# A change to a kernel

A Trainium2 kernel in Tile for eight cores. Each change is traced through the code before it is run; then its result is given, and at the end why.

## The inputs

From the reference program:

~~~python
kernel_name = 'mk_recurrent_d1_jaxref_r4_e6720c'
~~~

The reference program's inputs, by name, type and shape, before any split over the cores:

~~~text
L0_attn_x: bfloat16 [1, 2048, 512]
L0_attn_W_DQ: bfloat16 [128, 512]
L0_attn_W_UQ: bfloat16 [2048, 128]
L0_attn_W_QR: bfloat16 [1024, 128]
L0_attn_W_DKV: bfloat16 [128, 512]
L0_attn_W_UK: bfloat16 [2048, 128]
L0_attn_W_UV: bfloat16 [2048, 128]
L0_attn_W_KR: bfloat16 [64, 512]
L0_attn_W_O: bfloat16 [512, 2048]
L0_ffn_weight: bfloat16 [512, 512]
L0_ffn_lora_A: bfloat16 [8, 16, 512]
L0_ffn_lora_B: bfloat16 [8, 512, 16]
L0_ffn_router_w: bfloat16 [8, 512]
~~~

## The kernel

This version passes the check below.

~~~python
import math
import ml_dtypes
import numpy as np
import concourse.bass as bass
import concourse.tile as tile
from concourse import mybir
BF = mybir.dt.bfloat16
F32 = mybir.dt.float32
ALU = mybir.AluOpType
ACT = mybir.ActivationFunctionType
ENG = mybir.EngineType
GROUP = [list(range(8))]
D = 512
H = 16
NQ = 256
SCALE = 1.0 / math.sqrt(192.0)
CLIP = 80.0
PIECES = ((3, 0), (2, 0), (1, 0), (0, 1), (0, 0))
HI = math.exp(CLIP * SCALE)
LO = math.exp(-CLIP * SCALE)
def input_shard_spec():
    eight = ("core_a", "core_b", "hbm")
    return {
        "L0_attn_W_UQ": (eight, None),
        "L0_attn_W_UK": (eight, None),
        "L0_attn_W_QR": (eight, None),
        "L0_attn_W_UV": (eight, None),
        "L0_attn_W_O": (None, eight),
        "L0_ffn_weight": (eight, None),
    }
def _consts():
    bf = ml_dtypes.bfloat16
    ident = np.eye(128)
    p = np.zeros((64, 64))
    prot = np.zeros((64, 64))
    for j in range(32):
        p[2 * j, j] = 1
        p[2 * j + 1, 32 + j] = 1
        prot[2 * j + 1, j] = -1
        prot[2 * j, 32 + j] = 1
    perm2 = np.zeros((128, 256))
    for b in range(2):
        perm2[64 * b : 64 * b + 64, 64 * b : 64 * b + 64] = p
        perm2[64 * b : 64 * b + 64, 128 + 64 * b : 128 + 64 * b + 64] = prot
    permk = np.zeros((128, 128))
    permk[:64] = np.concatenate([p, prot], axis=1)
    fold = np.tile(np.eye(64), (2, 2))
    cb = np.concatenate([ident, perm2, permk, fold], axis=1).astype(bf)
    inv = 10000.0 ** (-np.arange(0, 64, 2, dtype=np.float32) / 64)
    f = inv[np.arange(128) % 32]
    cfk = np.zeros((8, 128, 256), np.float32)
    cfq = np.zeros((8, 128, 512), np.float32)
    cm = np.zeros((8, 128, 16), np.float32)
    for r in range(8):
        ang = (8 * np.arange(NQ) + r).astype(np.float32)[None, :] * f[:, None]
        cfq[r, :, :256] = np.cos(ang)
        cfq[r, :, 256:] = np.sin(ang)
        ang = (256 * r + np.arange(NQ)).astype(np.float32)[None, :] * f[:64, None]
        cfk[r] = np.concatenate([np.cos(ang), np.sin(ang)], axis=0)
        cm[r] = HI * ((8 * np.arange(16)[None, :] + r) >= np.arange(128)[:, None])
    return cb, cfk, cfq.astype(bf), cm.astype(bf)
def kernel(tc: tile.TileContext, ins: dict, outs: list) -> None:
    nc = tc.nc
    out = outs[0]
    a = {k.replace("L0_", ""): v[:] for k, v in ins.items()}
    cb_np, cfk_np, cfq_np, cm_np = _consts()
    cb_d = nc.inline_tensor(cb_np, name="cbt")
    cfk_d = nc.inline_tensor(cfk_np, name="cfkt")
    cfq_d = nc.inline_tensor(cfq_np, name="cfqt")
    cm_d = nc.inline_tensor(cm_np, name="cmt")
    pid = nc.sync.partition_id()
    with (
        tc.sbuf_pool(name="w", bufs=1) as w,
        tc.sbuf_pool(name="work", bufs=2) as wk,
        tc.psum_pool(name="ps", bufs=2) as ps,
    ):
        wall = w.tile([128, 8, 512], BF, name="wall")
        kc = w.tile([128, 8, NQ], BF, name="kc")
        kr = w.tile([128, 8, NQ], BF, name="kr")
        cn = w.tile([128, 8, NQ], BF, name="cn")
        wfall = w.tile([128, 8, 4, 64], BF, name="wfall")
        bm = w.tile([128, 8, 2, D], BF, name="bm")
        yall = [w.tile([128, 8, 256 if c else 128], BF, name=f"yall{c}{v}") for c, v in PIECES]
        with (
            tc.collective(
                replica_groups=GROUP,
                shared_outs=[t[:] for t in (wall, kc, kr, cn, wfall, bm, *yall)],
                sems=11,
            ) as cc,
            tc.manual_schedule(engines={ENG.PE, ENG.Activation, ENG.DVE, ENG.Pool, ENG.SP}),
        ):
            sems = iter(cc.sems)
            yall = dict(zip(PIECES, yall))
            body(tc, nc, cc, sems, a, out, w, wk, ps, pid,
                 (cb_d, cfk_d, cfq_d, cm_d), (wall, kc, kr, cn, wfall, bm, yall))
def body(tc, nc, cc, sems, a, out, w, wk, ps, pid, consts, shared):
    cb_d, cfk_d, cfq_d, cm_d = consts
    wall, kc, kr, cn, wfall, bm, yall = shared
    def send(dst, src, pattern):
        sem = next(sems)
        inc = cc.remote_dma_broadcast_einops(dst, src, remote_sem=sem, repeat=pattern)
        return lambda: cc.wait_inc(sem, inc, acquire=[dst])
    def load(eng, shape, name, src, dtype=BF):
        t = w.tile(shape, dtype, name=name)
        eng.dma_start(out=t[:], in_=src)
        return t
    def mine(src):
        return src[bass.ds(pid, 1)][0]
    heads = lambda ap: ap.rearrange("(h p) c -> p h c", p=128)
    x = a["attn_x"][0]
    cb = load(nc.scalar, [128, 640], "cb", cb_d[:])
    wdkv = load(nc.sync, [128, D], "wdkv", a["attn_W_DKV"])
    wkr = load(nc.scalar, [64, D], "wkr", a["attn_W_KR"])
    xk = w.tile([128, 2, D], BF, name="xk")
    xkv = x.rearrange("(r b p) d -> r b p d", b=2, r=8)
    for b in range(2):
        nc.sync.dma_start(out=xk[:, b, :], in_=xkv[bass.ds(pid, 1), b][0])
    wuk = load(nc.scalar, [128, 2, 128], "wuk", heads(a["attn_W_UK"]))
    xq = w.tile([128, 2, D], BF, name="xq")
    xqv = x.rearrange("(b p r) d -> r b p d", b=2, r=8)
    nc.sync.dma_start(out=xq[:, 1, :], in_=xqv[bass.ds(pid, 1), 1][0])
    wuq = load(nc.sync, [128, 2, 128], "wuq", heads(a["attn_W_UQ"]))
    wqr = load(nc.sync, [128, 128], "wqr", a["attn_W_QR"])
    cfk = load(nc.sync, [128, 256], "cfk", mine(cfk_d), F32)
    wdq = load(nc.sync, [128, D], "wdq", a["attn_W_DQ"])
    cfq = load(nc.sync, [128, 512], "cfq", mine(cfq_d))
    cm = load(nc.sync, [128, 16], "cm", mine(cm_d))
    nc.scalar.preload_act_table_set("natural_log_exp_and_others")
    ident = cb[:, 0:128]
    perm2 = cb[:, 128:384]
    permk = cb[0:64, 384:512]
    fold = cb[:, 512:640]
    ones = w.tile([128, 128], BF, name="ones")
    nc.gpsimd.memset(ones[:], 1.0)
    eps = w.tile([128, 1], F32, name="eps")
    nc.vector.memset(eps[:], 1e-5)
    def bank(dt=F32, tag="S"):
        return ps.tile([128, 512 if dt == F32 else 1024], dt, tag=tag, name=tag, bufs=dict(S=4, O=2, M=2)[tag])
    def small(dt=F32):
        return bank(dt)
    def misc(dt=F32):
        return bank(dt, "M")
    zero = w.tile([128, 256], BF, name="zero")
    nc.vector.memset(zero[:], 0.0)
    def warm(n):
        t = small()
        for _ in range(n):
            nc.tensor.matmul(t[:, 0:256], zero[:, 0:128], zero[:], start=True, stop=True)
    warm(12)
    flat = lambda t: t.rearrange("p a b -> p (a b)")
    wdkvT = w.tile([128, 4, 128], BF, name="wdkvT")
    t = small(BF)
    for k in range(4):
        nc.tensor.transpose(t[:, 128 * k : 128 * k + 128], wdkv[:, 128 * k : 128 * k + 128], ident)
    nc.scalar.copy(out=flat(wdkvT[:]), in_=t[:, 0:512])
    wkrT = w.tile([128, 4, 128], BF, name="wkrT")
    t = small()
    for k in range(4):
        nc.tensor.matmul(
            t[:, 128 * k : 128 * k + 128], wkr[:, 128 * k : 128 * k + 128], permk, start=True, stop=True
        )
    nc.scalar.copy(out=flat(wkrT[:]), in_=t[:])
    wme = w.tile([128, 512], BF, name="wme")
    twme = small()
    warm(6)
    for u in range(2):
        nc.tensor.matmul(
            twme[:, 128 * u : 128 * u + 128], wuq[:, u, :], wuk[:, u, :], start=True, stop=True
        )
    nc.tensor.matmul(twme[:, 256:512], wqr[:], perm2, start=True, stop=True)
    class Norm:
        def __init__(self, xt, name):
            self.x = xt
            self.st = w.tile([128, 2, 6], F32, name="st" + name)
            self.mv = w.tile([128, 2, 2], F32, name="mv" + name)
            self.rs = w.tile([128, 2], F32, name="rs" + name)
            self.xn = w.tile([128, 2, D], BF, name="xn" + name)
            self.xT = w.tile([128, 4, NQ], BF, name="xT" + name)
        def stats(self, b):
            nc.vector.bn_stats(out=self.st[:, b, :], in_=self.x[:, b, :])
        def aggr(self, *bs):
            for b in bs:
                nc.vector.bn_aggr(out=self.mv[:, b, :], in_=self.st[:, b, :])
        def rstd(self, bs):
            nc.scalar.activation(out=self.rs[:, bs], in_=self.mv[:, bs, 1], func=ACT.Ln, bias=eps[:])
            nc.scalar.activation(out=self.rs[:, bs], in_=self.rs[:, bs], func=ACT.Exp, scale=-0.5)
        def apply(self, *bs):
            for b in bs:
                nc.vector.tensor_scalar(
                    self.xn[:, b, :], self.x[:, b, :], self.mv[:, b, 0:1], self.rs[:, b : b + 1],
                    ALU.subtract, ALU.mult,
                )
        def transpose(self, b, copy, t):
            for k in range(4):
                nc.tensor.transpose(
                    t[:, 128 * k : 128 * k + 128], self.xn[:, b, 128 * k : 128 * k + 128], ident
                )
            copy(
                out=self.xT[:, :, 128 * b : 128 * b + 128],
                in_=t[:, 0:512].rearrange("p (a b) -> p a b", a=4),
            )
    nk, nq = Norm(xk, "k"), Norm(xq, "q")
    nk.stats(0)
    nk.stats(1)
    nk.aggr(0, 1)
    nk.rstd(slice(0, 2))
    nq.stats(1)
    nk.apply(0, 1)
    nq.aggr(1)
    nc.scalar.copy(out=wme[:], in_=twme[:])
    got_w = send(wall[:], wme[:], "R p f -> S p R f")
    warm(5)
    nk.transpose(0, nc.vector.tensor_copy, small(BF))
    nk.transpose(1, nc.scalar.copy, small(BF))
    nq.rstd(slice(1, 2))
    warm(4)
    kc_me = w.tile([128, NQ], BF, name="kc_me")
    kr_me = w.tile([128, NQ], BF, name="kr_me")
    cn_me = w.tile([128, NQ], BF, name="cn_me")
    t = small()
    for k in range(4):
        nc.tensor.matmul(t[:, 0:NQ], wkrT[:, k, :], nk.xT[:, k, :], start=k == 0, stop=k == 3)
    parts = wk.tile([128, NQ], BF, name="parts")
    nc.vector.tensor_tensor(parts[:], t[:, 0:NQ], cfk[:], ALU.mult)
    nq.apply(1)
    t = small()
    for k in range(4):
        nc.tensor.matmul(t[:, 0:NQ], wdkvT[:, k, :], nk.xT[:, k, :], start=k == 0, stop=k == 3)
    nc.scalar.copy(out=kc_me[:], in_=t[:, 0:NQ])
    got_kc = send(kc[:], kc_me[:], "R p f -> S p R f")
    t = small()
    nc.tensor.matmul(t[:, 0:NQ], fold, parts[:], start=True, stop=True)
    nc.scalar.copy(out=kr_me[:], in_=t[:, 0:NQ])
    got_kr = send(kr[:], kr_me[:], "R p f -> S p R f")
    first_late = cc.last_trigger
    t = small(BF)
    for b in range(2):
        nc.tensor.transpose(t[:, 128 * b : 128 * b + 128], kc_me[:, 128 * b : 128 * b + 128], ident)
    nc.scalar.copy(out=cn_me[:], in_=t[:, 0:256])
    got_cn = send(cn[:], cn_me[:], "R p f -> S p R f")
    def follow(dma):
        tc.add_manual_dep(
            dma.ins, first_late.ins.name,
            mybir.DependencyInfo(mybir.DependencyClass.Sync, mybir.DependencyReason.DATA),
            reason="after the keys",
        )
    follow(nc.sync.dma_start(out=xq[:, 0, :], in_=xqv[bass.ds(pid, 1), 0][0]))
    wf = w.tile([64, D], BF, name="wf")
    follow(nc.sync.dma_start(out=wf[:], in_=a["ffn_weight"]))
    la = load(nc.sync, [128, D], "la", a["ffn_lora_A"].rearrange("e r d -> (e r) d"))
    rw = load(nc.sync, [8, D], "rw", a["ffn_router_w"])
    wo = load(nc.sync, [128, 4, 256], "wo", a["attn_W_O"].rearrange("(t p) c -> p t c", p=128))
    wuv = load(nc.sync, [128, 2, 128], "wuv", heads(a["attn_W_UV"]))
    lb = w.tile([128, 4, 8, 16], BF, name="lb")
    for k in range(4):
        nc.sync.dma_start(
            out=lb[:, k],
            in_=a["ffn_lora_B"][:, 128 * k : 128 * k + 128, :].rearrange("e p r -> p e r"),
        )
    xe = w.tile([128, 4, 256], BF, name="xe")
    xev = x.rearrange("(c q r) (h e) -> r h q c e", c=4, r=8, h=2)
    for h in range(2):
        nc.sync.dma_start(out=xe[64 * h : 64 * h + 64], in_=xev[bass.ds(pid, 1), h][0])
    xs = w.tile([128, 2, 128], BF, name="xs")
    xsv = x[0:512].rearrange("(v q r) (h e) -> r h q v e", v=2, r=8, h=4)
    for h in range(4):
        nc.sync.dma_start(out=xs[32 * h : 32 * h + 32], in_=xsv[bass.ds(pid, 1), h][0])
    wdqT = w.tile([128, 4, 128], BF, name="wdqT")
    t = small(BF)
    for k in range(4):
        nc.tensor.transpose(t[:, 128 * k : 128 * k + 128], wdq[:, 128 * k : 128 * k + 128], ident)
    nc.scalar.copy(out=flat(wdqT[:]), in_=t[:, 0:512])
    nq.transpose(1, nc.vector.tensor_copy, small(BF))
    xqT = nq.xT
    cq = w.tile([128, NQ], BF, name="cq")
    def q_latent(b, t):
        for k in range(4):
            nc.tensor.matmul(
                t[:, 0:128], wdqT[:, k, :], xqT[:, k, 128 * b : 128 * b + 128], start=k == 0, stop=k == 3
            )
        nc.vector.tensor_copy(out=cq[:, 128 * b : 128 * b + 128], in_=t[:, 0:128])
    q_latent(1, small())
    got_w()
    qc = w.tile([128, H, NQ], BF, name="qc")
    qr = w.tile([128, 8, NQ], BF, name="qr")
    def q_content(c, g, tile_=misc):
        cols = slice(64 * c, 64 * c + 64)
        t = tile_()
        for u in range(8):
            nc.tensor.matmul(
                t[:, 64 * u : 64 * u + 64], wall[:, u, 128 * g : 128 * g + 128], cq[:, cols],
                start=True, stop=True,
            )
        yield
        (nc.vector.tensor_copy if g else nc.scalar.copy)(
            out=qc[:, 8 * g : 8 * g + 8, cols], in_=t[:].rearrange("p (h q) -> p h q", q=64)
        )
    def q_rope(c, g, tile_=misc):
        cols = slice(64 * c, 64 * c + 64)
        t = tile_()[:].rearrange("p (v u q) -> p v u q", v=2, u=4)
        for v in range(2):
            for u in range(4):
                nc.tensor.matmul(
                    t[:, v, u], wall[:, 4 * g + u, 256 + 128 * v : 384 + 128 * v], cq[:, cols],
                    start=True, stop=True,
                )
        yield
        parts = wk.tile([128, 2, 4, 64], BF, name="qparts")
        for v in range(2):
            nc.vector.tensor_tensor(
                parts[:, v], t[:, v],
                cfq[:, 256 * v + 64 * c : 256 * v + 64 * c + 64].unsqueeze(1).to_broadcast([128, 4, 64]),
                ALU.mult,
            )
        nc.vector.tensor_tensor(qr[:, 4 * g : 4 * g + 4, cols], parts[:, 0], parts[:, 1], ALU.add)
    def q_turn():
        nq.stats(0)
        nq.aggr(0)
        nq.rstd(slice(0, 1))
        yield
        nq.apply(0)
        yield
    def q_late():
        nq.transpose(0, nc.vector.tensor_copy, misc(BF))
        yield
    def q_late2():
        q_latent(0, misc())
        yield
    def run(*tasks):
        for t in tasks:
            next(t)
        for t in tasks:
            next(t, None)
    for g in range(2):
        run(q_content(3, g, small), q_rope(3, g, small))
    state = {}
    def share_ffn():
        wf_me = w.tile([128, 4, 64], BF, name="wf_me")
        t = misc(BF)
        for k in range(4):
            nc.tensor.transpose(
                t[:, 64 * k : 64 * k + 64], wf[:, 128 * k : 128 * k + 128], ident[0:64, 0:64]
            )
        yield
        nc.vector.tensor_copy(out=flat(wf_me[:]), in_=t[:, 0:256])
        state["wf"] = send(wfall[:], wf_me[:], "R p k f -> S p R k f")
    woT = w.tile([128, 2, D], BF, name="woT")
    b_me = w.tile([128, 2, D], BF, name="b_me")
    def turn_wo(u):
        t = misc(BF)
        for k in range(4):
            nc.tensor.transpose(t[:, 128 * k : 128 * k + 128], wo[:, k, 128 * u : 128 * u + 128], ident)
        yield
        nc.vector.tensor_copy(out=woT[:, u, :], in_=t[:, 0:512])
    def absorb_vo(u):
        t = misc()
        nc.tensor.matmul(t[:], wuv[:, u, :], woT[:, u, :], start=True, stop=True)
        yield
        nc.vector.tensor_copy(out=b_me[:, u, :], in_=t[:])
        if u == 1:
            state["bm"] = send(bm[:], b_me[:], "R p v f -> S p R v f")
    laT = w.tile([128, 4, 136], BF, name="laT")
    lbT = w.tile([128, D], BF, name="lbT")
    axT = w.tile([128, 2, 128], BF, name="axT")
    gate = w.tile([128, 4, 256], F32, name="gate")
    def turn_a():
        t = misc(BF)
        for k in range(4):
            nc.tensor.transpose(t[:, 136 * k : 136 * k + 128], la[:, 128 * k : 128 * k + 128], ident)
            nc.tensor.transpose(
                t[:, 136 * k + 128 : 136 * k + 136], rw[:, 128 * k : 128 * k + 128], ident[0:8, 0:8]
            )
        yield
        nc.vector.tensor_copy(out=flat(laT[:]), in_=t[:, 0:544])
    def turn_b():
        t = misc(BF)
        for u in range(4):
            nc.tensor.transpose(
                t[:, 128 * u : 128 * u + 128], lb[:, u].rearrange("p e r -> p (e r)"), ident
            )
        yield
        nc.vector.tensor_copy(out=lbT[:], in_=t[:, 0:512])
    ax = w.tile([128, 2, 8, 16], BF, name="ax")
    def route():
        t = misc()[:, 0:272].rearrange("p (b f) -> p b f", b=2)
        for b in range(2):
            for k in range(4):
                nc.tensor.matmul(
                    t[:, b], xqT[:, k, 128 * b : 128 * b + 128], laT[:, k, :], start=k == 0, stop=k == 3
                )
        yield
        lg = wk.tile([128, 2, 8], F32, name="lg")
        nc.vector.tensor_copy(out=lg[:], in_=t[:, :, 128:136])
        axu = wk.tile([128, 2, 128], F32, name="axu")
        nc.scalar.copy(out=axu[:], in_=t[:, :, 0:128])
        top = wk.tile([128, 2, 8], F32, name="top")
        for b in range(2):
            nc.vector.max(out=top[:, b], in_=lg[:, b])
        dl = wk.tile([128, 2, 8], F32, name="dl")
        nc.vector.tensor_tensor(dl[:], lg[:], top[:, :, 0:1].to_broadcast([128, 2, 8]), ALU.subtract)
        pr = wk.tile([128, 2, 8], F32, name="pr")
        nc.scalar.activation(out=pr[:], in_=dl[:], func=ACT.Exp)
        two = wk.tile([128, 2, 8], F32, name="two")
        nc.vector.memset(two[:, :, 2:8], -3.0e38)
        nc.vector.tensor_copy(out=two[:, :, 0:2], in_=top[:, :, 0:2])
        rest = wk.tile([128, 2, 8], F32, name="rest")
        for b in range(2):
            nc.vector.match_replace(
                out=rest[:, b], in_to_replace=two[:, b], in_values=lg[:, b], imm_value=-3.0e38
            )
        keep = wk.tile([128, 2, 8], F32, name="keep")
        nc.vector.tensor_tensor(keep[:], lg[:], rest[:], ALU.not_equal)
        yield
        wd = wk.tile([128, 2, 8], F32, name="wd")
        nc.vector.tensor_tensor(wd[:], pr[:], keep[:], ALU.mult)
        sm = wk.tile([128, 2], F32, name="sm")
        nc.vector.reduce_sum(out=sm[:], in_=wd[:], axis=mybir.AxisListType.X)
        rc = wk.tile([128, 2], F32, name="rc")
        nc.vector.reciprocal(out=rc[:], in_=sm[:])
        for b in range(2):
            nc.vector.tensor_scalar(wd[:, b], wd[:, b], rc[:, b : b + 1], 2.0, ALU.mult, ALU.mult)
        for b in range(2):
            nc.vector.tensor_tensor(
                ax[:, b], axu[:, b].rearrange("p (e r) -> p e r", e=8),
                wd[:, b].unsqueeze(2).to_broadcast([128, 8, 16]), ALU.mult,
            )
    def route_end():
        t = misc(BF)
        for b in range(2):
            nc.tensor.transpose(
                t[:, 128 * b : 128 * b + 128], ax[:, b].rearrange("p e r -> p (e r)"), ident
            )
        yield
        nc.vector.tensor_copy(out=flat(axT[:]), in_=t[:, 0:256])
    def gate_of(b):
        if b == 1:
            state["wf"]()
        z = misc()
        for u in range(2):
            c = 2 * b + u
            if c:
                groups = [[(slice(64 * c, 64 * c + 64), 256 * u, 256, 64 * h, h) for h in range(2)]]
            else:
                groups = [
                    [(slice(32 * v, 32 * v + 32), 128 * v, 128, 32 * h, h) for h in range(4)] for v in range(2)
                ]
            for parts, k in [(parts, k) for parts in groups for k in range(5)]:
                for q, col, n, p, h in parts:
                    o = z[p : p + q.stop - q.start, col : col + n]
                    if k < 4:
                        rhs = wfall[:, n // 64 * h : n // 64 * h + n // 64, k, :]
                        nc.tensor.matmul(o, xqT[:, k, q], rhs, start=k == 0, stop=False)
                    else:
                        nc.tensor.matmul(
                            o, axT[:, b, q.start - 128 * b : q.stop - 128 * b], lbT[:, n * h : n * h + n],
                            start=False, stop=True,
                        )
        yield
        zs = wk.tile([128, 512], F32, name="zs")
        zc = wk.tile([128, 512], F32, name="zc")
        nc.vector.tensor_copy(out=zs[:], in_=z[:])
        nc.gpsimd.tensor_scalar(zc[:], zs[:], -80.0, None, ALU.max)
        yield
        nc.scalar.activation(out=zc[:], in_=zc[:], func=ACT.Exp, scale=-1.0)
        nc.scalar.activation(out=zc[:], in_=zc[:], func=ACT.Ln, bias=1.0)
        yield
        nc.scalar.activation(out=zc[:], in_=zc[:], func=ACT.Exp, scale=-1.0)
        nc.gpsimd.tensor_tensor(
            gate[:, 2 * b : 2 * b + 2, :], zs[:].rearrange("p (a b) -> p a b", a=2),
            zc[:].rearrange("p (a b) -> p a b", a=2), ALU.mult,
        )
    lo, hi = slice(0, 64), slice(64, 128)
    def blk(tile_, j, rows):
        return tile_[rows, j // 2, 128 * (j % 2) : 128 * (j % 2) + 128]
    def width(c, j):
        return 64 - 16 * max(0, j - 4 * c)
    def scores(pair):
        tiles = []
        for c, j in pair:
            wd = width(c, j)
            q = slice(64 * c + 64 - wd, 64 * c + 64)
            s = [bank(), bank()]
            for g in range(2):
                nc.tensor.matmul(
                    s[g][:, 0 : 8 * wd], blk(kc, j, slice(0, 128)), qc[:, 8 * g : 8 * g + 8, q],
                    start=True, stop=False,
                )
            tiles.append((c, j, wd, q, s))
        for c, j, wd, q, s in tiles:
            for g, rows in enumerate((lo, hi)):
                nc.tensor.matmul(
                    s[g][:, 0 : 8 * wd], blk(kr, j, rows), qr[rows, :, q], start=False, stop=True
                )
        return tiles
    def exps(c, j, wd, q, s, between=None):
        pt = wk.tile([128, 1024], BF, name="pt", bufs=8)
        for g in range(2):
            nc.scalar.activation(
                out=pt[:, 8 * wd * g : 8 * wd * g + 8 * wd], in_=s[g][:, 0 : 8 * wd], func=ACT.Exp, scale=SCALE
            )
            if g == 0 and between:
                between()
        return pt
    def clip(p3, diagonal):
        if diagonal:
            nc.vector.scalar_tensor_tensor(
                out=p3[:, :, 0:16], in0=p3[:, :, 0:16], scalar=LO,
                in1=cm[:].unsqueeze(1).to_broadcast([128, p3.shape[1], 16]), op0=ALU.max, op1=ALU.min,
            )
            p3 = p3[:, :, 16:]
        if p3.shape[2]:
            nc.vector.tensor_scalar(p3, p3, HI, LO, ALU.min, ALU.max)
    def soft(c, j, wd, pt):
        p3 = pt[:, 0 : 16 * wd].rearrange("p (h q) -> p h q", h=H)
        clip(p3, j >= 4 * c)
        odd = j % 2
        key = ("acc", c, odd)
        if j < 2:
            state[key] = p3
        elif j < 4:
            first, state[key] = state[key], wk.tile([128, H, 64], BF, name=f"acc{odd}")
            (nc.gpsimd if odd else nc.vector).tensor_tensor(state[key][:], first, p3, ALU.add)
        else:
            acc = state[key][:, :, 64 - wd :]
            (nc.gpsimd if odd else nc.vector).tensor_tensor(acc, acc, p3, ALU.add)
        return p3
    def half_blocks(v):
        return [[(0, 32), (1, 32)], [(2, 32), (3, 16)]] if v else [[(0, 32), (1, 16)]]
    def half_scores(v):
        banks = []
        for blocks in half_blocks(v):
            pair = [bank(), bank()]
            for j, wd in blocks:
                q = slice(32 * v + 32 - wd, 32 * v + 32)
                for g in range(2):
                    o = pair[g][:, 256 * (j % 2) : 256 * (j % 2) + 8 * wd]
                    nc.tensor.matmul(
                        o, blk(kc, j, slice(0, 128)), qc[:, 8 * g : 8 * g + 8, q],
                        start=(j, wd) == blocks[0], stop=False,
                    )
            banks.append((blocks, pair))
        for blocks, pair in banks:
            for j, wd in blocks:
                q = slice(32 * v + 32 - wd, 32 * v + 32)
                for g, rows in enumerate((lo, hi)):
                    o = pair[g][:, 256 * (j % 2) : 256 * (j % 2) + 8 * wd]
                    nc.tensor.matmul(o, blk(kr, j, rows), qr[rows, :, q], start=False, stop=(j, wd) == blocks[1])
        return banks
    def half_soft(v, banks):
        out_ = []
        for blocks, pair in banks:
            pt = wk.tile([128, 2, 512], BF, name="pth", bufs=4)
            n = 256 + 8 * blocks[1][1]
            for g in range(2):
                nc.scalar.activation(out=pt[:, g, 0:n], in_=pair[g][:, 0:n], func=ACT.Exp, scale=SCALE)
            for j, wd in blocks:
                ps_ = []
                for g in range(2):
                    p3 = pt[:, g, 256 * (j % 2) : 256 * (j % 2) + 8 * wd].rearrange("p (h q) -> p h q", h=8)
                    clip(p3, j >= 2 * v)
                    ps_.append(p3)
                out_.append((j, wd, ps_))
        return out_
    def half_values(v, probs_):
        o = bank(tag="O")[:].rearrange("p (h q) -> p h q", q=32)
        l = misc()[:].rearrange("p (h q) -> p h q", q=32)
        n = len(probs_)
        for dst, sums in ((l, True), (o, False)):
            for g in range(2):
                for i, (j, wd, ps_) in enumerate(probs_):
                    nc.tensor.matmul(
                        dst[:, 8 * g : 8 * g + 8, 32 - wd :], ones[:] if sums else blk(cn, j, slice(0, 128)),
                        ps_[g], start=i == 0, stop=i == n - 1,
                    )
        return o, l
    def half_normalise(v, o, l):
        oT = wk.tile([128, H, 32], BF, name="oTh")
        rl = wk.tile([128, H, 32], F32, name="rlh")
        for f, s in ((ACT.Ln, 1.0), (ACT.Exp, -1.0)):
            for g in range(2):
                hs = slice(8 * g, 8 * g + 8)
                nc.scalar.activation(out=rl[:, hs], in_=(l if f == ACT.Ln else rl)[:, hs], func=f, scale=s)
        for g in range(2):
            hs = slice(8 * g, 8 * g + 8)
            nc.vector.tensor_tensor(oT[:, hs], o[:, hs], rl[:, hs], ALU.mult)
        return oT
    def half_project(v, oT):
        t = misc()
        for u in range(H):
            for h in range(4):
                nc.tensor.matmul(
                    t[32 * h : 32 * h + 32, 0:128], oT[:, u, :],
                    bm[:, u % 8, u // 8, 128 * h : 128 * h + 128], start=u == 0, stop=u == H - 1,
                )
        sg = wk.tile([128, 128], F32, name="sgh")
        nc.vector.tensor_tensor(sg[:], t[:, 0:128], gate[:, 0, 128 * v : 128 * v + 128], ALU.mult)
        y = wk.tile([128, 128], BF, name="yh")
        nc.vector.tensor_tensor(y[:], sg[:], xs[:, v, :], ALU.add)
        ya = yall[0, v]
        send(ya[:], y[:], "R p f -> S p R f")()
        ov = out[0][0:512].rearrange("(v q r) (h e) -> v h q r e", v=2, r=8, h=4)
        for h in range(4):
            (nc.scalar if h % 2 else nc.sync).dma_start(out=ov[v, h], in_=ya[32 * h : 32 * h + 32])
    def values(c, j, p3):
        wd = width(c, j)
        if j == 0:
            state["o", c] = [
                bank(tag="O")[:].rearrange("p (h q) -> p h q", q=64) for _ in range(2)
            ]
        first, last = j == 0, j == 4 * c + 3
        o0, o1 = (o[:, :, 64 - wd :] for o in state["o", c])
        for g, o in enumerate((o0, o1)):
            nc.tensor.matmul(
                o, blk(cn, j, slice(0, 128)), p3[:, 8 * g : 8 * g + 8, :], start=first, stop=last
            )
    def normalise(c, g, tile_=misc):
        l = tile_()
        for odd in range(2):
            acc = state["acc", c, odd][:].rearrange("p h q -> p (h q)")
            nc.tensor.matmul(
                l[:], ones[:], acc[:, 512 * g : 512 * g + 512], start=odd == 0, stop=odd == 1
            )
        yield
        if g == 0:
            state["oT", c] = wk.tile([128, H, 64], BF, name="oT", bufs=4)
        rl = wk.tile([128, 512], F32, name="rl")
        nc.scalar.activation(out=rl[:], in_=l[:], func=ACT.Ln)
        nc.scalar.activation(out=rl[:], in_=rl[:], func=ACT.Exp, scale=-1.0)
        yield
        nc.vector.tensor_tensor(
            state["oT", c][:, 8 * g : 8 * g + 8, :], state["o", c][g],
            rl[:].rearrange("p (h q) -> p h q", q=64), ALU.mult,
        )
    def project(c):
        if c == 3:
            state["bm"]()
        oT = state["oT", c]
        t = misc()
        for u in range(H):
            for h in range(2):
                nc.tensor.matmul(
                    t[64 * h : 64 * h + 64, 0:256], oT[:, u, :],
                    bm[:, u % 8, u // 8, 256 * h : 256 * h + 256], start=u == 0, stop=u == H - 1,
                )
        yield
        sg = wk.tile([128, 256], F32, name="sg")
        nc.vector.tensor_tensor(sg[:], t[:, 0:256], gate[:, c, :], ALU.mult)
        y = wk.tile([128, 256], BF, name="y")
        nc.vector.tensor_tensor(y[:], sg[:], xe[:, c, :], ALU.add)
        send(yall[c, 0][:], y[:], "R p f -> S p R f")()
        ov = out[0].rearrange("(c q r) (h e) -> c h q r e", c=4, r=8, h=2)
        for h in range(2):
            nc.sync.dma_start(out=ov[c, h], in_=yall[c, 0][64 * h : 64 * h + 64])
    got_kc()
    got_kr()
    got_cn()
    order = (3, 2, 1)
    pairs = [((c, j), (c, j + 1)) for c in order for j in range(0, 4 * c + 4, 2)]
    first_of = {c: next(i for i, p in enumerate(pairs) if p[0][0] == c) for c in order}
    n = len(pairs)
    work = [
        q_content(2, 0), q_rope(2, 0), q_content(2, 1), q_rope(2, 1),
        q_turn(), q_late(), q_late2(), share_ffn(),
        turn_wo(0), turn_wo(1), turn_a(), absorb_vo(0),
        absorb_vo(1), turn_b(), route(), None,
        route_end(), normalise(3, 0), normalise(3, 1), q_content(1, 0),
        q_rope(1, 0), gate_of(1), q_content(1, 1), q_rope(1, 1),
        project(3), q_content(0, 0), gate_of(0), q_rope(0, 0),
        None, normalise(2, 0), normalise(2, 1), q_content(0, 1),
        q_rope(0, 1), project(2),
    ]
    open_ = []
    def go_on(keep=None):
        for t in list(open_):
            if t is not keep and next(t, "end") == "end":
                open_.remove(t)
    def start_task(task=None):
        task = task or (work.pop(0) if work else None)
        if task is not None:
            next(task)
            open_.append(task)
    probs, done_v = {}, 0
    def values_until(m):
        nonlocal done_v
        while done_v < m:
            for u, p3 in zip(pairs[done_v], probs.pop(done_v)):
                values(*u, p3)
            done_v += 1
    for b in range(n):
        t0, t1 = scores(pairs[b])
        start_task()
        pt0 = exps(*t0, between=go_on)
        p0 = soft(*t0[:3], pt0)
        pt1 = exps(*t1)
        p1 = soft(*t1[:3], pt1)
        probs[b] = (p0, p1)
        c = pairs[b][0][0]
        values_until(first_of[c] if c != 3 and b < first_of[c] + 2 else b)
        start_task()
        go_on()
    def finish(*tasks):
        for t in tasks:
            for _ in t:
                pass
    assert not work
    finish(*open_)
    s1 = half_scores(1)
    values_until(n)
    ends = [normalise(1, g) for g in range(2)]
    for e in ends:
        next(e)
    p1 = half_soft(1, s1)
    finish(*ends)
    s0 = half_scores(0)
    ol1 = half_values(1, p1)
    p0 = half_soft(0, s0)
    t1 = half_normalise(1, *ol1)
    pr1 = project(1)
    next(pr1)
    ol0 = half_values(0, p0)
    finish(pr1)
    t0 = half_normalise(0, *ol0)
    half_project(1, t1)
    half_project(0, t0)
~~~

## The check

Each version is built for the chip and then run in the instruction-level simulator with its race detector on. The run must end, and the outputs must be finite and agree with the reference within bounds. A version can fail by a data race, a semaphore race, a deadlock, NaN or inf, wrong values, a read of memory that it has not written, or a refusal by the build. The simulator fills memory that was never written with NaN and refuses most reads of bytes that still belong to an earlier tile. Tile gives a tile its slot at its first write; tiles of one tag take their slots in the order in which the code first writes them, while other ready work may be reordered; a deadlock over slots is found when the kernel is built.

## Change 1, to the kernel above

~~~diff
--- before.py
+++ after.py
@@ -109,18 +109,18 @@
     heads = lambda ap: ap.rearrange("(h p) c -> p h c", p=128)
     x = a["attn_x"][0]
     cb = load(nc.scalar, [128, 640], "cb", cb_d[:])
-    wdkv = load(nc.sync, [128, D], "wdkv", a["attn_W_DKV"])
-    wkr = load(nc.scalar, [64, D], "wkr", a["attn_W_KR"])
+    wkr = load(nc.sync, [64, D], "wkr", a["attn_W_KR"])
+    wuq = load(nc.scalar, [128, 2, 128], "wuq", heads(a["attn_W_UQ"]))
+    wuk = load(nc.scalar, [128, 2, 128], "wuk", heads(a["attn_W_UK"]))
+    wqr = load(nc.scalar, [128, 128], "wqr", a["attn_W_QR"])
     xk = w.tile([128, 2, D], BF, name="xk")
     xkv = x.rearrange("(r b p) d -> r b p d", b=2, r=8)
     for b in range(2):
         nc.sync.dma_start(out=xk[:, b, :], in_=xkv[bass.ds(pid, 1), b][0])
-    wuk = load(nc.scalar, [128, 2, 128], "wuk", heads(a["attn_W_UK"]))
     xq = w.tile([128, 2, D], BF, name="xq")
     xqv = x.rearrange("(b p r) d -> r b p d", b=2, r=8)
     nc.sync.dma_start(out=xq[:, 1, :], in_=xqv[bass.ds(pid, 1), 1][0])
-    wuq = load(nc.sync, [128, 2, 128], "wuq", heads(a["attn_W_UQ"]))
-    wqr = load(nc.sync, [128, 128], "wqr", a["attn_W_QR"])
+    wdkv = load(nc.sync, [128, D], "wdkv", a["attn_W_DKV"])
     cfk = load(nc.sync, [128, 256], "cfk", mine(cfk_d), F32)
     wdq = load(nc.sync, [128, D], "wdq", a["attn_W_DQ"])
     cfq = load(nc.sync, [128, 512], "cfq", mine(cfq_d))
@@ -148,11 +148,6 @@
             nc.tensor.matmul(t[:, 0:256], zero[:, 0:128], zero[:], start=True, stop=True)
     warm(12)
     flat = lambda t: t.rearrange("p a b -> p (a b)")
-    wdkvT = w.tile([128, 4, 128], BF, name="wdkvT")
-    t = small(BF)
-    for k in range(4):
-        nc.tensor.transpose(t[:, 128 * k : 128 * k + 128], wdkv[:, 128 * k : 128 * k + 128], ident)
-    nc.scalar.copy(out=flat(wdkvT[:]), in_=t[:, 0:512])
     wkrT = w.tile([128, 4, 128], BF, name="wkrT")
     t = small()
     for k in range(4):
@@ -162,12 +157,18 @@
     nc.scalar.copy(out=flat(wkrT[:]), in_=t[:])
     wme = w.tile([128, 512], BF, name="wme")
     twme = small()
-    warm(6)
     for u in range(2):
         nc.tensor.matmul(
             twme[:, 128 * u : 128 * u + 128], wuq[:, u, :], wuk[:, u, :], start=True, stop=True
         )
     nc.tensor.matmul(twme[:, 256:512], wqr[:], perm2, start=True, stop=True)
+    nc.scalar.copy(out=wme[:], in_=twme[:])
+    got_w = send(wall[:], wme[:], "R p f -> S p R f")
+    warm(6)
+    wdkvT = w.tile([128, 4, 128], BF, name="wdkvT")
+    tdkv = small(BF)
+    for k in range(4):
+        nc.tensor.transpose(tdkv[:, 128 * k : 128 * k + 128], wdkv[:, 128 * k : 128 * k + 128], ident)
     class Norm:
         def __init__(self, xt, name):
             self.x = xt
@@ -207,13 +208,12 @@
     nq.stats(1)
     nk.apply(0, 1)
     nq.aggr(1)
-    nc.scalar.copy(out=wme[:], in_=twme[:])
-    got_w = send(wall[:], wme[:], "R p f -> S p R f")
-    warm(5)
+    warm(3)
     nk.transpose(0, nc.vector.tensor_copy, small(BF))
     nk.transpose(1, nc.scalar.copy, small(BF))
+    nc.scalar.copy(out=flat(wdkvT[:]), in_=tdkv[:, 0:512])
     nq.rstd(slice(1, 2))
-    warm(4)
+    warm(3)
     kc_me = w.tile([128, NQ], BF, name="kc_me")
     kr_me = w.tile([128, NQ], BF, name="kr_me")
     cn_me = w.tile([128, NQ], BF, name="cn_me")
@@ -292,7 +292,7 @@
                 start=True, stop=True,
             )
         yield
-        (nc.vector.tensor_copy if g else nc.scalar.copy)(
+        (nc.vector.tensor_copy if g and c < 3 else nc.scalar.copy)(
             out=qc[:, 8 * g : 8 * g + 8, cols], in_=t[:].rearrange("p (h q) -> p h q", q=64)
         )
     def q_rope(c, g, tile_=misc):
@@ -613,23 +613,29 @@
             nc.tensor.matmul(
                 o, blk(cn, j, slice(0, 128)), p3[:, 8 * g : 8 * g + 8, :], start=first, stop=last
             )
-    def normalise(c, g, tile_=misc):
-        l = tile_()
-        for odd in range(2):
-            acc = state["acc", c, odd][:].rearrange("p h q -> p (h q)")
-            nc.tensor.matmul(
-                l[:], ones[:], acc[:, 512 * g : 512 * g + 512], start=odd == 0, stop=odd == 1
-            )
-        yield
+    def release(c):
+        osb = state["osb", c] = wk.tile([128, H, 64], F32, name="osb")
+        for g in range(2):
+            nc.vector.tensor_copy(out=osb[:, 8 * g : 8 * g + 8, :], in_=state["o", c][g])
+    def normalise(c, g):
         if g == 0:
+            acc = state["acc", c, 0]
+            nc.vector.tensor_tensor(acc[:], acc[:], state["acc", c, 1][:], ALU.add)
             state["oT", c] = wk.tile([128, H, 64], BF, name="oT", bufs=4)
+        hs = slice(8 * g, 8 * g + 8)
+        l = misc()
+        nc.tensor.matmul(
+            l[:], ones[:], state["acc", c, 0][:, hs].rearrange("p h q -> p (h q)"), start=True, stop=True
+        )
+        yield
         rl = wk.tile([128, 512], F32, name="rl")
         nc.scalar.activation(out=rl[:], in_=l[:], func=ACT.Ln)
+        yield
         nc.scalar.activation(out=rl[:], in_=rl[:], func=ACT.Exp, scale=-1.0)
         yield
+        src = state["osb", c][:, hs] if ("osb", c) in state else state["o", c][g]
         nc.vector.tensor_tensor(
-            state["oT", c][:, 8 * g : 8 * g + 8, :], state["o", c][g],
-            rl[:].rearrange("p (h q) -> p h q", q=64), ALU.mult,
+            state["oT", c][:, hs], src, rl[:].rearrange("p (h q) -> p h q", q=64), ALU.mult
         )
     def project(c):
         if c == 3:
@@ -663,11 +669,11 @@
         q_turn(), q_late(), q_late2(), share_ffn(),
         turn_wo(0), turn_wo(1), turn_a(), absorb_vo(0),
         absorb_vo(1), turn_b(), route(), None,
-        route_end(), normalise(3, 0), normalise(3, 1), q_content(1, 0),
-        q_rope(1, 0), gate_of(1), q_content(1, 1), q_rope(1, 1),
-        project(3), q_content(0, 0), gate_of(0), q_rope(0, 0),
-        None, normalise(2, 0), normalise(2, 1), q_content(0, 1),
-        q_rope(0, 1), project(2),
+        route_end(), q_content(1, 0), q_rope(1, 0), normalise(3, 0),
+        gate_of(1), normalise(3, 1), q_content(1, 1), q_rope(1, 1),
+        q_content(0, 0), None, project(3), gate_of(0),
+        q_rope(0, 0), normalise(2, 0), q_content(0, 1), normalise(2, 1),
+        q_rope(0, 1), None, None, project(2),
     ]
     open_ = []
     def go_on(keep=None):
@@ -683,9 +689,12 @@
     def values_until(m):
         nonlocal done_v
         while done_v < m:
+            c, j = pairs[done_v][0]
             for u, p3 in zip(pairs[done_v], probs.pop(done_v)):
                 values(*u, p3)
             done_v += 1
+            if j == 4 * c + 2 and c > 1:
+                release(c)
     for b in range(n):
         t0, t1 = scores(pairs[b])
         start_task()
@@ -695,7 +704,7 @@
         p1 = soft(*t1[:3], pt1)
         probs[b] = (p0, p1)
         c = pairs[b][0][0]
-        values_until(first_of[c] if c != 3 and b < first_of[c] + 2 else b)
+        values_until(first_of[c] if c != 3 and b == first_of[c] else b)
         start_task()
         go_on()
     def finish(*tasks):
~~~

### Trace

1. The hunks in order.
 - Loads: `wkr` moves to the sync queue, `wuq` and `wqr` to the scalar queue, and `wdkv` goes after `xq`'s second half. Tiles and shapes are unchanged.
 - The first `wdkvT` block leaves. It returns as `tdkv` (tag S) after `warm(6)`, and its copy comes after both `nk.transpose` calls.
 - The `wme` copy and `got_w` send move up. The warm counts change to 3 and 3.
 - - `q_content`: for c = 3 both g use `nc.scalar.copy`.
 - New `release(c)`: tile `osb`, F32 [128,16,64], read from the O banks.
 - `normalise` adds the two accumulators in place, uses one matmul per g, and gains a yield.
 - The `work` list is reordered to 36 entries.
 - `values_until` calls `release`, and its call site's condition changes.

2. Moved loads: is each tile written before it is read? `wuq`, `wuk` and `wqr` are loaded before the `twme` matmuls, `wkr` before the `wkrT` matmuls, and `wdkv` before the `tdkv` transposes. The same names carry the same shapes. Different issuing queues give no completion order, but each tile's loader and reader are tracked through the tile, so each reader waits for its own load.

3. S banks, four slots. First writes run: `warm(12)` slot 0, the `wkrT` tile 1, `twme` 2, `warm(6)` 3, `tdkv` 0, `warm(3)` 1, `nk.transpose(0)` 2, `nk.transpose(1)` 3, then the second `warm(3)`. Can `tdkv`'s long life block PE? It reuses slot 0, whose warm tile has no reader. Slot 2 needs the `wme` copy, which ACT reaches after the `wkrT` copy; both depend only on earlier PE work. The last warm takes a slot freed by a warm or by the ACT copy `out=flat(wdkvT[:]), in_=tdkv[:, 0:512]`. On ACT that copy sits behind the `nk.transpose(1)` copy, whose transposes precede the warm on PE. No cycle forms.

4. `wdkvT` is read at `wdkvT[:, k, :]` in the `kc_me` matmuls, which come after its copy in the code. All 512 columns are written by the four transposes and copied.

5. `got_w` sends earlier. `wme` is fully written (256 columns from two matmuls, 256 from `perm2`) and never rewritten. Semaphores: wall, kc, kr, cn, wf, bm make 6, yall makes 5 more, total 11, matching `sems=11`. The sequence of sends is unchanged and equal on all cores. `first_late` is still taken after the `kr` send.

6. Work count. Pairs number 8 + 6 + 4 = 18, with two `start_task` calls each, so 36 pops. The list holds 4+4+4+4, then 4 (indices 16–19), 4 (20–23), 4 (24–27), 4 (28–31), 4 (32–35), which is 36. `assert not work` holds.

7. Call site: `first_of[c] if c != 3 and b == first_of[c] else b` is b in both arms. So b = 8 does pairs up to 7, and b = 9 does pair 8.

8. `release`. At b = 8 pair 7 is ((3,14),(3,15)); j = 14 = 4·3+2, so `release(3)` runs after those values. Two whole banks, 8×64 fp32 each, go by VectorE to `osb`, each copy reading one PSUM input. `values(2,0)` first writes new O tiles at b = 9, after the only remaining readers were emitted, so the O slots come free without PE waiting on itself. At b = 14 pair 13 has j = 10, so `release(2)` runs; c = 1's O tiles start at b = 15. For c = 1, `c > 1` is false, and `normalise` takes `state["o", 1][g]`. Two `osb` buffers of 4 KiB serve two uses.

9. First trips of `normalise`. `normalise(3,0)` has index 19: b = 9, second start. Soft for c = 3 ended at b = 7, so both accumulators are final. The add on VectorE reads acc1, last written by GpSimd; the tile dependency orders that, and it writes acc0 before the matmul reads it. Ln is at b = 9's end, Exp at b = 10's between, the multiply at b = 10's end. `normalise(3,1)` (index 21, b = 10) reads the already summed acc0 and must not add again: the add is under `if g == 0`. Its multiply falls at b = 11's end.

10. Is any reader too early? `project(3)` is index 26, b = 13: oT was finished at b = 11. `gate_of(1)` (index 20) ends at b = 11's between, before the gate read. `axT` comes from `route_end` at b = 8. `normalise(2,0)` is index 29, b = 14 second, after soft of pair 13 and after `release(2)` in the same trip; its multiply is at b = 15's end. `normalise(2,1)` multiplies at b = 16's end, and `project(2)` starts at b = 17 second. Its last step runs in that trip's `go_on`.

11. Queries. `q_content(1,*)` are indices 17 and 22, `q_rope(1,*)` 18 and 23, so all are done by b = 11; scores for c = 1 start at b = 14. The c = 0 tasks 24, 28, 30, 32 end by b = 16; `half_scores` runs after the loop.

12. M banks, two slots. From b = 8 the order is route_end, content, rope, normalise, gate, normalise, content, rope, content, project, gate, rope, normalise, content, normalise, rope, project. Each first-slot tile is read in the same trip's between step, each second-slot one in the same trip's final `go_on`: Ln was split off, yet it is the step that reads `l`. So every tile's reader is emitted before the following M tile is allocated, and PE cannot hold itself up. After the loop, two `normalise(1,g)` tiles fill both slots; `finish(*ends)` reads both before `half_values` asks for a third.

13. Tags in SBUF. `rl` has two buffers; (3,0)'s is read at b = 10's end before (3,1)'s Ln in `open_` order. acc0 has two buffers: c = 1 writes at b = 15, and c = 3's last read was the matmul at b = 10. `oT` has 4 buffers for 3 uses.

14. Values. The denominator is ones·(acc0+acc1), with one extra bf16 rounding of about 2^-9 relative per element, averaged over 128 rows. The multiply's operands are both [128,8,64]; `osb` keeps fp32. Sums stay positive because columns hold unmasked terms of at least LO, so Ln is finite.

15. The riskiest new access is the reuse of the O banks by `values(2,0)` and `values(1,0)` while c = 3's and c = 2's results are still needed. `release(c)`, emitted inside `values_until` before the next c begins, closes it. No fault was found on any path; the forecast is that the version passes.

Verdict before the run: it passes the check (chance of passing: 90 in 100).

### Result

The version passed the check.

## Why change 1 passed

A near version read memory that it had not written, or went out of bounds:

~~~text
concourse.bass_interp.WorkerFailure: Worker process crashed during simulation: 1 (exit code 1), 2 (exit code 1), 3 (exit code 1), 4 (exit code 1), 5 (exit code 1), 6 (exit code 1), 7 (exit code 1), 8 (exit code 1)
Worker 1 raised RuntimeError: Attempt to read data for sbuf tensor oT_1182 (id: 137) accessed memory that's uninitialized
(The other workers' errors are in this exception's `raised`, and on stderr.)
~~~

From that version to this one:

~~~diff
--- before.py
+++ after.py
@@ -671,8 +671,8 @@
         absorb_vo(1), turn_b(), route(), None,
         route_end(), q_content(1, 0), q_rope(1, 0), normalise(3, 0),
-        gate_of(1), q_content(1, 1), normalise(3, 1), q_rope(1, 1),
-        q_content(0, 0), project(3), gate_of(0), q_rope(0, 0),
-        q_content(0, 1), None, q_rope(0, 1), normalise(2, 0),
-        None, normalise(2, 1), None, project(2),
+        gate_of(1), normalise(3, 1), q_content(1, 1), q_rope(1, 1),
+        q_content(0, 0), None, project(3), gate_of(0),
+        q_rope(0, 0), normalise(2, 0), q_content(0, 1), normalise(2, 1),
+        q_rope(0, 1), None, None, project(2),
     ]
     open_ = []
~~~

The place most easily broken is the read of `oT` in `project`. Its second half is written only by the fourth `next` of `normalise(c, 1)`, counting its start; the split after Ln added one of the four. Each trip resumes open tasks twice: in `between=go_on` and at the trip's end.

In this version `normalise(2, 1)` is entry 31. It starts second in trip 15, does Ln at that trip's end, Exp in trip 16's between step, and the multiply at trip 16's end. `project(2)`, entry 35, starts second in trip 17, after the write. `normalise(3, 1)` (entry 21) multiplies at the end of trip 11, and `project(3)` (entry 26) starts in trip 13.

In the near version `normalise(2, 1)` was entry 33: start and Ln in trip 16, Exp in trip 17's between step, multiply at trip 17's end. `project(2)`, again entry 35, emitted its matmuls before that multiply, so heads 8 to 15 were unwritten. The message names `oT_1182` but no group; the code leaves only c = 2, since in the near version `normalise(3, 1)` (entry 22) multiplies in trip 12's between step, before `project(3)` (entry 25) starts, and `finish(*ends)` completes both `normalise(1, g)` before `project(1)` starts.

The rule, from the code: a task's reads must be emitted after the writing resume, because a read waits only for writes emitted before it. Moving `normalise(2, 1)` from entry 33 to entry 31 ensures this; both lists hold four `None` entries, and `project(2)` stays at entry 35.

On a chip. No chip run of this version is shown, and a pass in the simulator leaves that open.

The trace in hindsight. Step 10 decided it: "its multiply is at b = 15's end" for g = 0, and for g = 1 "multiplies at b = 16's end, and `project(2)` starts at b = 17 second"; both recount correctly. Step 15 ranked the O-bank reuse as the riskiest access, while the near version's failure was the order of `normalise(2, 1)` and `project(2)`, which step 10 had already closed. The build settles that the S-bank and M-bank orders of steps 3 and 12 do not deadlock, and the pass settles, for the simulator, the rounding of step 14.

To carry over. When a generator task gains a yield or the work list is reordered, count the resumes from each writer's start slot to its last write, and check that the reader's start slot comes after it.
